# A change to a kernel

A Trainium2 kernel in raw Bass. Each change is traced through the code before it is run; then its result is given, and at the end why.

## The inputs

From the reference program:

~~~python
kernel_name = 'mk_xattn_ffn_d1_seqx_r8_e2d1ea'
~~~

The reference program's inputs, by name, type and shape:

~~~text
x: float32 [4, 256, 128]
ctx_768: float32 [4, 1601, 96]
L0_xattn_Wq: float32 [128, 512]
L0_xattn_Wk: float32 [96, 512]
L0_xattn_Wv: float32 [96, 512]
L0_xattn_Wo: float32 [512, 128]
L0_xattn_bo: float32 [128]
L0_ffn_router_w: float32 [128, 8]
L0_ffn_router_b: float32 [8]
L0_ffn_sw1: float32 [128, 256]
L0_ffn_sb1: float32 [256]
L0_ffn_sw2: float32 [256, 128]
L0_ffn_sb2: float32 [128]
L0_ffn_rw1: float32 [8, 128, 256]
L0_ffn_rb1: float32 [8, 256]
L0_ffn_rw2: float32 [8, 256, 128]
L0_ffn_rb2: float32 [8, 128]
~~~

## The kernel

This version passes the check below.

~~~python
from contextlib import ExitStack
import concourse.bass as bass
from concourse import mybir
P = 128
WARM = 22
TOP = 2
RING = 3
LAG = 2
MOST = 2
LEAD = 1.8
ALU = mybir.AluOpType
ACT = mybir.ActivationFunctionType
F32 = mybir.dt.float32
F32R = mybir.dt.float32r
AX = mybir.AxisListType
LN_EPS = 1e-5
def key_units(chunks):
    return [list(range(c, min(c + 2, chunks))) for c in range(0, chunks, 2)]
COST = {"max": 1.3, "v": 1.2, "turn": 2.4, "g": 2.4, "shift": 1.2, "y": 1.0, "yt": 6.0, "xt": 1.5, "sums": 4.5,
        "router": 2.0, "wrow": 1.0, "v0": 0.0, "stats": 2.0, "normal": 1.0,
        "xn": 2.4, "rank": 5.0}
def plan(batches, pairs, chunks, heads_per_pair, tiles, blocks, halves, experts):
    units = key_units(chunks)
    n_units = len(units)
    turns = [("turn", b, g) for b in range(batches) for g in range((chunks + 3) // 4)]
    per_batch = len(turns) // batches
    order = [(b, p) for b in range(batches) for p in range(pairs)]
    tasks = turns[:2] + [("g", 0, 0)] + turns[2:per_batch]
    n_v0 = 0
    late = []
    for n, (b, p) in enumerate(order):
        maxima = [("max", b, p, i, t, k) for i in range(heads_per_pair) for t in range(tiles)
                  for k in range(blocks)]
        put = dict(late)
        if n == 1:
            put.update({4: ("stats", 1), 8: ("stats", 2), 12: ("normal", 1)})
        if n == 2:
            put.update({3: ("stats", 3), 5: ("normal", 2), 7: ("xn", 0), 9: ("normal", 3), 11: ("xn", 1)})
        if n + 1 < len(order):
            nb, np_ = order[n + 1]
            if np_ == 0:
                for g in range(per_batch):
                    put[5 + 2 * g] = turns[nb * per_batch + g]
            put[len(maxima) - 3] = ("g", nb, np_)
        for m, task in enumerate(maxima):
            tasks.append(task)
            if n == 0 and m % 2 and n_v0 < chunks:
                tasks.append(("v0", n_v0))
                n_v0 += 1
            if m in put:
                tasks.append(put[m])
        late = [(2, ("shift", b, p))]
        if n == 0:
            rest = [("v0", c) for c in range(n_v0, chunks)]
            tasks += rest[:2] + [("shift", b, p)] + rest[2:]
            start = len(tasks)
            late = []
        if n + 1 == len(order):
            tasks.append(("shift", b, p))
    last_of = {t: n + 1 for n, t in enumerate(tasks)}
    main, held = [], []
    for b, p in order:
        q = order[order.index((b, p)) - 1] if (b, p) != (0, 0) else None
        for u, unit in enumerate(units):
            for j, c in enumerate(unit):
                if p == 0 and b:
                    main.append(("ring", ("v", b, c)))
                main.append(("scores", (b, p, u, j)))
            held += [("values", (b, p, u, j)) for j in range(len(unit))]
            if u % 2:
                main += held[:-4]
                held = held[-4:]
            elif u == n_units - 1:
                main += held[:4]
                held = held[4:]
            if q and u == 1:
                main.append(("take", q))
            if (b, p) == order[-1]:
                main += [("w2", e) for e in range(experts) if e * n_units // experts == u]
            if q and u == 2:
                main.append(("ring", ("sums",) + q))
            if q and q[1] == pairs - 1 and u in (4, 5, 6):
                main.append((("ring", ("y", q[0])), ("ring", ("yt", q[0])), ("norm", q[0]))[u - 4])
            if q and q[1] == 0 and q[0] and u == 0:
                main.append(("ring", ("xt", q[0] - 1)))
            if q and q[1] == 0 and q[0] and q[0] % (batches // halves) == 0:
                h = q[0] * halves // batches - 1
                if u in (3, 4, 6):
                    main += {3: [("ring", ("router", h)), ("exp", h)], 4: [("rank", h), ("best", h)],
                             6: [("ring", ("wrow", h))]}[u]
    main += held + [("take", order[-1])]
    def cost(x):
        return COST[x[1][0]] if x[0] == "ring" else COST.get(x[0], 0.0)
    steps = sum(kind == "scores" for kind, _ in main)
    spread = steps * (batches * pairs - LEAD) / (batches * pairs)
    total = sum(COST[t[0]] for t in tasks[start:]) + sum(cost(x) for x in main)
    def event(task):
        return (task[0], task[1]) if task[0] in ("v0", "stats", "normal") else ("ring", task)
    out, done, step, spent, last = [event(t) for t in tasks[:start]], start, 0, 0.0, None
    for x in main:
        kind, w = x
        if kind == "scores":
            step += 1
        if kind == "scores" or kind == "values" and last != "values":
            need = last_of[("shift", w[0], w[1])] if kind == "scores" else 0
            put = 0
            while done < len(tasks) and (done < need or put < MOST and spent + COST[tasks[done][0]] / 2 < total * step / spread):
                out.append(event(tasks[done]))
                spent += COST[tasks[done][0]]
                done += 1
                put += 1
        out.append(x)
        spent += cost(x)
        last = kind
    return out
def plan_experts(experts, chunks, halves, last_pair):
    b = last_pair[0]
    between = {0: [("ring", ("sums",) + last_pair)], 1: [("ring", ("y", b))], 2: [("ring", ("yt", b))],
               3: [("norm", b)], 4: [("ring", ("xt", b))], 5: [("ring", ("router", halves - 1))],
               6: [("exp", halves - 1)], 7: [("rank", halves - 1)], 8: [("best", halves - 1)]}
    out, n, waiting = [], 0, []
    for h in range(halves):
        for turn, e in enumerate([experts] + list(range(experts))):
            if e < experts:
                out.append(("ring", ("spread", h, e)))
            new = list(range(n, n + chunks))
            out += [("first", i) for i in new]
            out += [("weigh", i) for i in new if e < experts]
            out += [("split", i) for i in new]
            waiting.append(new)
            if len(waiting) > LAG:
                out += [("second", i) for i in waiting.pop(0)]
            if h and turn == LAG - 1:
                out.append(("out", h - 1))
            if h and turn == LAG:
                out.append(("back", h - 1))
            if h == 0:
                out += between.get(turn, [])
            if h == 1 and turn == 0:
                out.append(("ring", ("wrow", halves - 1)))
            n += chunks
    return (out + [("second", i) for new in waiting for i in new]
            + [("out", halves - 1), ("back", halves - 1)])
def build(nc, x, ctx_768, Wq, Wk, Wv, Wo, bo, router_w, router_b, sw1, sb1, sw2, sb2, rw1, rb1, rw2, rb2, out):
    B, S, D = x.shape
    L, C = ctx_768.shape[1:]
    INNER = Wq.shape[1]
    E, _, H = rw1.shape
    DH = 64
    HEADS = INNER // DH
    PAIRS = HEADS // 2
    T = S // P
    NT = B * T
    FULL = L // P
    REST = L - FULL * P
    CH = FULL + 1
    UNITS = key_units(CH)
    NU = len(UNITS)
    ROWC = C
    BLOCKS = 4
    BW = -(-L // BLOCKS)
    BW += BW % 2
    SCALE = float(DH) ** -0.5
    NE = E + 1
    HK = H // P
    HALF = 512
    NHALF = B * S // HALF
    TH = HALF // P
    WLO = 32
    assert D == P and 2 * DH == P and 0 < REST <= P and C + 1 <= P
    steps = plan(B, PAIRS, CH, 2, T, BLOCKS, NHALF, NE) + plan_experts(E, HK, NHALF, (B - 1, PAIRS - 1))
    ring_no = {w: k for k, w in enumerate(w for kind, w in steps if kind == "ring")}
    def turn_columns(g):
        return 4 * g * P, min(4 * g * P + 4 * P, L)
    def unit_no(b, p, u):
        return (b * PAIRS + p) * NU + u
    with ExitStack() as ctx:
        def sb(name, shape, dt=F32):
            return ctx.enter_context(nc.sbuf_tensor(name, shape, dt))
        def sem(name):
            return ctx.enter_context(nc.semaphore(name))
        ident = sb("ident", [P, P])
        x_sb = sb("x_sb", [P, NT, D])
        x1 = sb("x1", [P, NT, D])
        xn = sb("xn", [P, NT, D])
        stats = sb("stats", [P, NT, 6])
        mv = sb("mv", [P, NT, 2])
        veps = sb("veps", [P, NT])
        rstd = sb("rstd", [P, NT])
        neg_half = sb("neg_half", [P, NT])
        xnT_hi = sb("xnT_hi", [P, B * S], F32R)
        xnT_lo = sb("xnT_lo", [P, B * S], F32R)
        ctx_raw = sb("ctx_raw", [P, 2, CH, C])
        ctxT_hi_all = sb("ctxT_hi", [P, 2, L], F32R)
        ctxT_lo_all = sb("ctxT_lo", [P, 2, L], F32R)
        ctxT_hi, ctxT_lo = ctxT_hi_all[0:C + 1], ctxT_lo_all[0:C]
        v_sb = sb("v_sb", [P, CH, INNER])
        g_hi_all = sb("g_hi", [P, 2, HEADS, S], F32R)
        g_lo_all = sb("g_lo", [P, 2, HEADS, S], F32R)
        g_hi, g_lo = g_hi_all[0:C + 1], g_lo_all[0:C]
        early = sb("early", [P, 2, INNER])
        wq_sb = early[:, 0, :]
        wk_sb = early[0:C, 1, :]
        wv_hi = sb("wv_hi", [C, INNER], F32R)
        wv_lo = sb("wv_lo", [C, INNER], F32R)
        m_all = sb("m", [D, 2, HEADS, C], F32R)
        m_hi, m_lo = m_all[:, 0], m_all[:, 1]
        wo_sb = sb("wo_sb", [P, PAIRS, D])
        maxes = sb("maxes", [P, 2, 2 * T, BLOCKS])
        neg_max = sb("neg_max", [P, 2, 2 * T, C + 1])
        probs = sb("probs", [P, 4, 2, 2 * S])
        wv_sb = probs[0:C, 2, 0, :]
        wqT = probs[:, 3, 0, :].rearrange("p (c d) -> p c d", c=PAIRS)
        wkT = probs[:, 3, 1, 0:PAIRS * C].rearrange("p (c d) -> p c d", c=PAIRS)
        work = sb("work", [P, 2, 2 * PAIRS * S])
        psum_keys = work[:, 0, :].rearrange("p (a b c) -> p a b c", a=2, b=2)
        ones = sb("ones", [P, DH])
        rden = sb("rden", [P, S])
        o_raw = sb("o_raw", [P, S])
        oT = work[:, 1, :].rearrange("p (a b c) -> p a b c", a=2, b=PAIRS)
        yT = sb("yT", [P, S])
        freed = sb("freed", [1, 1])
        bias_rows = sb("bias_rows", [NE * HK + 1, P])
        biasT = sb("biasT", [P, NE * HK + 1])
        w1_sb = work[:].rearrange("p a b -> p (a b)")[:, 0:NE * H].rearrange("p (e h) -> p e h", e=NE)
        w1_hi = sb("w1_hi", [D, NE, H], F32R)
        w1_lo = sb("w1_lo", [D, NE, H], F32R)
        w2_hi = sb("w2_hi", [P, NE, HK, D], F32R)
        w2_sb = ctx_raw[:].rearrange("p a b c -> p (a b c)")[:, 0:NE * HK * D].rearrange(
            "p (e k d) -> p e k d", e=NE, k=HK)
        rw_sb = sb("rw_sb", [D, E])
        rw_hi = sb("rw_hi", [D, E], F32R)
        rw_lo = sb("rw_lo", [D, E], F32R)
        rb_sb = sb("rb_sb", [P, E])
        b2_rows = sb("b2_rows", [P, D])
        select = sb("select", [P, E], F32R)
        selectf = sb("selectf", [P, E])
        before = sb("before", [P, E, E])
        logit = sb("logit", [P, TH, E])
        lmax = sb("lmax", [P, TH])
        lexp = sb("lexp", [P, TH, E])
        lsum = sb("lsum", [P, TH])
        rsum = sb("rsum", [P, TH])
        rprob = sb("rprob", [P, TH, E])
        beats = sb("beats", [P, TH, E, E])
        ties = sb("ties", [P, TH, E, E])
        rank = sb("rank", [P, TH, E])
        weight = sb("weight", [P, TH, E])
        wrow = early[:].rearrange("p a b -> p (a b)").rearrange("p (t r) -> p t r", t=NT)
        wT = sb("wT", [P, B * S], F32R)
        w_hi = sb("w_hi", [P, TH, E], F32R)
        outT = xn[:].rearrange("p (h t) d -> p h (t d)", h=NHALF)
        out_sb = x_sb
        hid = probs[:, 0:2, :, :].rearrange("p a b c -> p (a b) c")
        hid_w = probs[:, 2:4, :, :].rearrange("p a b c -> p (a b) c")
        hid_hi, hid_lo = (t[:].rearrange("p a h s -> p (a h s)").rearrange("p (n c) -> p n c", c=HALF)
                          for t in (g_hi_all, g_lo_all))
        SPLITS = hid_hi.shape[1]
        def w2_lo(e):
            per = L // (HK * D)
            t = (ctxT_hi_all, ctxT_lo_all)[e // per]
            return t[:, B % 2, e % per * HK * D:(e % per + 1) * HK * D].rearrange("p (k d) -> p k d", k=HK)
        ps = ctx.enter_context(nc.psum_tensor("ps", [P, 8, 512], F32))
        def s_bank(n, c):
            return ps[:, 2 * (n % 2) + c, :]
        def ring(k):
            return ps[:, 4 + k % RING, :]
        o_bank = ps[:, 4 + RING, 0:S]
        HB = 3
        def out_bank(h):
            return ps[:, (7, 3)[h % 2], :]
        s_wqk, s_x0, s_x, s_wv = sem("loaded_wqk"), sem("loaded_x0"), sem("loaded_x"), sem("loaded_wv")
        s_ctx = [sem(f"loaded_ctx{b}") for b in range(B)]
        s_wo, s_bias, s_w1, s_w2 = sem("loaded_wo"), sem("loaded_bias"), sem("loaded_w1"), sem("loaded_w2")
        s_rw, s_b2 = sem("loaded_router"), sem("loaded_b2")
        pool_done = sem("pool_done")
        consts_ready = sem("consts_ready")
        w_split = sem("w_split")
        rstd_ready = sem("rstd_ready")
        var_ready = sem("var_ready")
        dve_done = sem("dve_done")
        setup_filled = sem("setup_filled")
        setup_taken = sem("setup_taken")
        xn_ready = sem("xn_ready")
        s_bias_turned = sem("bias_turned")
        ring_filled = sem("ring_filled")
        ring_taken = sem("ring_taken")
        max_ready = sem("max_ready")
        scores_ready = sem("scores_ready")
        probs_ready = sem("probs_ready")
        values_done = sem("values_done")
        summed = sem("summed")
        sums_ready = sem("sums_ready")
        o_raw_ready = sem("o_raw_ready")
        o_taken = sem("o_taken")
        v0_filled, v0_taken = sem("v0_filled"), sem("v0_taken")
        first_ready = sem("first_ready")
        turn_hi = sem("turn_hi")
        logit_ready, lexp_ready, w_ready = sem("logit_ready"), sem("lexp_ready"), sem("w_ready")
        h_ready, hid_ready, hidw_ready = sem("h_ready"), sem("hid_ready"), sem("hidw_ready")
        hid_hi_ready, hid_lo_ready = sem("hid_hi_ready"), sem("hid_lo_ready")
        w2_split = sem("w2_split")
        w2_done = sem("w2_done")
        outT_taken = sem("outT_taken")
        back_filled, out_ready, s_out = sem("back_filled"), sem("out_ready"), sem("stored")
        def activations(n):
            return (hid if items[n][1] == E else hid_w)[:, n % 4, :]
        def m_parts(i):
            hp = PAIRS // 2
            hi, lo = (m.rearrange("p (a two) c -> p two a c", two=2)[:, :, i * hp:(i + 1) * hp, :]
                      for m in (m_hi, m_lo))
            return hi, lo, ps[:, (2, 0)[i]:(4, 2)[i], 0:hp * C].rearrange("p two (a c) -> p two a c", a=hp)
        block = ctx.enter_context(nc.Block())
        items = [(h, e, k) for h in range(NHALF) for e in [E] + list(range(E)) for k in range(HK)]
        NI = len(items)
        LAST_LO = NI - HK
        weighed, count = {}, 0
        for n, (h, e, k) in enumerate(items):
            count += e < E
            weighed[n] = count
        LAST_UNIT = B * PAIRS * NU
        LAST_PAIR = (B - 1, PAIRS - 1)
        assert (LAST_UNIT - 1) % 4 == 3
        def add_probabilities(ops, engine, then_own, w):
            b, p, u, _ = w
            n, pair = unit_no(b, p, u), b * PAIRS + p
            acc = psum_keys[:, pair % 2]
            if u == 0:
                return
            engine.wait_ge(summed, pair * (NU - 1) + u - 1)
            engine.wait_ge(probs_ready, n + 1)
            pr = probs[:, n % 4]
            if u == 1:
                if pair >= 2:
                    engine.wait_ge(ring_filled, ring_no[("sums",) + divmod(pair - 2, PAIRS)] + 1)
                ops.tensor_tensor(acc, probs[:, (n - 1) % 4], pr, ALU.add).then_inc(summed, 1)
            elif u < NU - 1:
                ops.tensor_tensor(acc, acc, pr, ALU.add).then_inc(summed, 1)
            else:
                then_own(ops.tensor_tensor(acc[:, 0], acc[:, 0], acc[:, 1], ALU.add))
                ops.tensor_tensor(acc[0:REST, 0], acc[0:REST, 0], pr[0:REST, 0], ALU.add).then_inc(summed, 1)
        @block.sync
        def _(sp):
            sp.dma_start(wq_sb[:], Wq).then_inc(s_wqk, 16)
            sp.dma_start(wk_sb[:], Wk).then_inc(s_wqk, 16)
            for b in range(B):
                if b >= 2:
                    sp.wait_ge(ring_taken, ring_no[("turn", b - 2, (CH + 3) // 4 - 1)] + 1)
                sp.dma_start(ctx_raw[:, b % 2, 0:FULL, :],
                             ctx_768[b, 0:FULL * P].rearrange("(p j) d -> p j d", j=FULL)).then_inc(s_ctx[b], 16)
                sp.dma_start(ctx_raw[0:REST, b % 2, FULL, :], ctx_768[b, FULL * P:L]).then_inc(s_ctx[b], 16)
                if b == 0:
                    sp.dma_start(wv_sb, Wv).then_inc(s_wv, 16)
                    sp.dma_start(w1_sb[:, 0:E], rw1.rearrange("e d h -> d e h")).then_inc(s_w1, 16)
                    sp.dma_start(w1_sb[:, E], sw1).then_inc(s_w1, 16)
                    sp.dma_start(rw_sb[:], router_w).then_inc(s_rw, 16)
                    sp.dma_start(rb_sb[:], router_b.rearrange("(o e) -> o e", o=1).to_broadcast([P, E])
                                 ).then_inc(s_rw, 16)
                    sp.dma_start(bias_rows[0:E * HK], rb1.rearrange("e (k p) -> (e k) p", p=P)).then_inc(s_bias, 16)
                    sp.dma_start(bias_rows[E * HK:NE * HK], sb1.rearrange("(k p) -> k p", p=P)).then_inc(s_bias, 16)
                    sp.dma_start(bias_rows[NE * HK:NE * HK + 1], bo.rearrange("(k p) -> k p", p=P)
                                 ).then_inc(s_bias, 16)
                if b == 1:
                    sp.dma_start(wo_sb[:], Wo.rearrange("(c p) d -> p c d", p=P)).then_inc(s_wo, 16)
                    sp.wait_ge(pool_done, 4)
                    sp.dma_start(b2_rows[0:E], rb2).then_inc(s_b2, 16)
                    sp.dma_start(b2_rows[WLO:WLO + E], rb2).then_inc(s_b2, 16)
                    sp.dma_start(b2_rows[E:E + 1], sb2.rearrange("(o d) -> o d", o=1)).then_inc(s_b2, 16)
            sp.wait_ge(ring_taken, ring_no[("turn", B - 1, (CH + 3) // 4 - 1)] + 1)
            sp.dma_start(w2_sb[:, 0:E], rw2.rearrange("e (k p) d -> p e k d", p=P)).then_inc(s_w2, 16)
            sp.dma_start(w2_sb[:, E], sw2.rearrange("(k p) d -> p k d", p=P)).then_inc(s_w2, 16)
            for h in range(NHALF):
                sp.wait_ge(out_ready, h + 1)
                bb = HALF // S
                sp.dma_start(out[h * bb:(h + 1) * bb].rearrange("b (p j) d -> p b (j d)", j=T),
                             out_sb[:, h * TH:(h + 1) * TH, :].rearrange("p (b j) d -> p b (j d)", j=T)
                             ).then_inc(s_out, 16)
            sp.wait_ge(s_out, 16 * NHALF)
        @block.gpsimd
        def _(pool):
            g = nc.gpsimd
            done = [0]
            def own(ins):
                done[0] += 1
                ins.then_inc(pool_done, 1)
            def then_own(ins):
                own(ins)
                pool.wait_ge(pool_done, done[0])
            def inverse_roots(tiles, round_no):
                pool.wait_ge(var_ready, round_no)
                g.tensor_tensor(rstd[:, tiles], veps[:, tiles], neg_half[:, tiles], ALU.pow).then_inc(rstd_ready, 1)
            own(g.memset(ones[:], 1.0))
            own(g.memset(neg_half[:], -0.5))
            then_own(g.memset(ident[:], 0.0))
            g.affine_select(out=ident[:], in_=ident[:], compare_op=ALU.not_equal, fill=1.0, base=0,
                            pattern=[[-1, P]], channel_multiplier=1).then_inc(consts_ready, 1)
            for ap, value in ((b2_rows, 0.0), (neg_max, 0.0), (selectf, 0.0)):
                own(g.memset(ap[:], value))
            then_own(g.memset(before[:], 1.0))
            inverse_roots(slice(0, T), 1)
            pool.wait_ge(s_wv, 16)
            then_own(g.tensor_copy(wv_hi[:], wv_sb))
            g.tensor_tensor(wv_lo[:], wv_sb, wv_hi[:].bitcast(F32), ALU.subtract).then_inc(w_split, 1)
            for base in (0, -WLO):
                then_own(g.affine_select(out=selectf[:], in_=selectf[:], compare_op=ALU.not_equal, fill=1.0,
                                         base=base, pattern=[[-1, E]], channel_multiplier=1))
            g.tensor_copy(select[:], selectf[:]).then_inc(consts_ready, 1)
            g.affine_select(out=before[:], in_=before[:], compare_op=ALU.is_gt, fill=0.0, base=0,
                            pattern=[[1, E], [-1, E]], channel_multiplier=0).then_inc(consts_ready, 1)
            pool.wait_ge(consts_ready, 3)
            g.memset(ctxT_hi[C:C + 1, :, :].bitcast(F32), 1.0).then_inc(consts_ready, 1)
            pool.wait_ge(consts_ready, 4)
            pool.wait_ge(s_w1, 32)
            pool.wait_ge(s_rw, 32)
            own(g.tensor_copy(w1_hi[:], w1_sb))
            then_own(g.tensor_copy(rw_hi[:], rw_sb[:]))
            g.tensor_tensor(w1_lo[:], w1_sb, w1_hi[:].bitcast(F32), ALU.subtract).then_inc(w_split, 1)
            g.tensor_tensor(rw_lo[:], rw_sb[:], rw_hi[:].bitcast(F32), ALU.subtract).then_inc(w_split, 1)
            pool.wait_ge(w_split, 3)
            for kind, w in steps:
                if kind == "stats":
                    inverse_roots(slice(w * T, w * T + T), w + 1)
                if kind == "ring" and w[0] == "yt":
                    inverse_roots(slice(w[1] * T, w[1] * T + T), B + w[1] + 1)
                if kind == "split":
                    if w >= LAST_LO:
                        continue
                    pool.wait_ge(hid_hi_ready, w + 1)
                    if w >= SPLITS:
                        pool.wait_ge(w2_done, w - SPLITS + 1)
                    g.tensor_tensor(hid_lo[:, w % SPLITS, :], activations(w), hid_hi[:, w % SPLITS, :].bitcast(F32),
                                    ALU.subtract).then_inc(hid_lo_ready, 1)
                if kind != "scores" or w[3]:
                    continue
                if w[:2] != LAST_PAIR:
                    add_probabilities(g, pool, then_own, w)
        @block.scalar
        def _(act):
            xv = x_sb[:].rearrange("p (b j) d -> p b (j d)", j=T)
            xd = x.rearrange("b (p j) d -> p b (j d)", j=T)
            act.dma_start(xv[:, 0:1], xd[:, 0:1]).then_inc(s_x0, 16)
            act.dma_start(xv[:, 1:B], xd[:, 1:B]).then_inc(s_x, 16)
            act.wait_ge(setup_filled, 1)
            nc.scalar.copy(wqT, ps[:, 0, :].rearrange("p (c d) -> p c d", c=PAIRS)).then_inc(first_ready, 1)
            act.wait_ge(setup_filled, 2)
            nc.scalar.copy(wkT, ps[:, 1, 0:PAIRS * C].rearrange("p (c d) -> p c d", c=PAIRS)
                           ).then_inc(first_ready, 1)
            act.wait_ge(setup_filled, 4)
            hi, _, src = m_parts(1)
            nc.scalar.copy(hi, src).then_inc(first_ready, 1)
            for kind, w in steps:
                if kind == "ring" and w[0] == "turn" and w[1] == 0:
                    act.wait_ge(ring_filled, ring_no[w] + 1)
                    c0, c1 = turn_columns(w[2])
                    nc.scalar.copy(ctxT_hi[0:C, 0, c0:c1], ring(ring_no[w])[0:C, 0:c1 - c0]).then_inc(turn_hi, 1)
                elif kind == "v0":
                    rows = P if w < FULL else REST
                    act.wait_ge(v0_filled, w + 1)
                    nc.scalar.copy(v_sb[0:rows, w, :], ps[0:rows, w % 4, :]).then_inc(v0_taken, 1)
                elif kind == "scores" and w[3] == 0:
                    n, u = unit_no(*w[:3]), w[2]
                    act.wait_ge(scores_ready, n + 1)
                    if n == 2:
                        act.wait_ge(w_split, 1)
                    if n >= 4:
                        act.wait_ge(values_done, n - 3)
                        pair, uu = (n - 4) // NU, (n - 4) % NU
                        act.wait_ge(summed, pair * (NU - 1) + max(uu, 1))
                    wide = len(UNITS[u])
                    rows = P if wide == 2 else REST
                    s = ps[0:rows, 2 * (n % 2):2 * (n % 2) + wide, :]
                    nc.scalar.activation(probs[0:rows, n % 4, 0:wide, :], s, ACT.Exp,
                                         scale=SCALE).then_inc(probs_ready, 1)
                elif kind == "take":
                    pair = w[0] * PAIRS + w[1]
                    act.wait_ge(values_done, NU * (pair + 1))
                    if pair:
                        act.wait_ge(o_taken, pair)
                    nc.scalar.copy(o_raw[:], o_bank).then_inc(o_raw_ready, 1)
                elif kind == "exp":
                    act.wait_ge(logit_ready, w + 1)
                    nc.scalar.activation(lexp[:], logit[:], ACT.Exp).then_inc(lexp_ready, 1)
                elif kind == "first":
                    n, e, k = w, items[w][1], items[w][2]
                    act.wait_ge(h_ready, n + 1)
                    if n == 0:
                        act.wait_ge(s_bias_turned, 1)
                        act.wait_ge(values_done, LAST_UNIT - 1)
                        act.wait_ge(summed, B * PAIRS * (NU - 1) - 2)
                    if n >= 4:
                        if items[n - 4][1] == E:
                            act.wait_ge(hid_lo_ready, n - 3)
                        else:
                            act.wait_ge(hidw_ready, weighed[n - 4])
                    c = e * HK + k
                    nc.scalar.activation(hid[:, n % 4, :], ps[:, n % HB, :], ACT.Gelu,
                                         bias=biasT[:, c:c + 1]).then_inc(hid_ready, 1)
        @block.vector
        def _(dve):
            v = nc.vector
            count = [0]
            def then_own(ins):
                count[0] += 1
                ins.then_inc(dve_done, 1)
                dve.wait_ge(dve_done, count[0])
            def halves(hi, lo, src, signal):
                then_own(v.tensor_copy(hi, src))
                v.tensor_tensor(lo, src, hi.bitcast(F32), ALU.subtract).then_inc(signal, 1)
            def moments(src, tiles):
                for t in tiles:
                    ins = v.bn_stats(stats[:, t, :], src[:, t, :])
                then_own(ins)
                for t in tiles:
                    ins = v.bn_aggr(mv[:, t, :], stats[:, t, :])
                then_own(ins)
                ts = slice(tiles[0], tiles[-1] + 1)
                v.tensor_scalar(veps[:, ts], mv[:, ts, 1], LN_EPS, None, ALU.add).then_inc(var_ready, 1)
            def normal(src, tiles, round_no):
                dve.wait_ge(rstd_ready, round_no)
                for t in tiles:
                    ins = v.tensor_scalar(xn[:, t, :], src[:, t, :], mv[:, t, 0:1], rstd[:, t:t + 1],
                                          ALU.subtract, ALU.mult)
                ins.then_inc(xn_ready, 1)
            dve.wait_ge(s_x0, 16)
            moments(x_sb, range(T))
            normal(x_sb, range(T), 1)
            dve.wait_ge(setup_filled, 3)
            halves(*m_parts(0), setup_taken)
            dve.wait_ge(setup_filled, 5)
            halves(xnT_hi[:, 0:S], xnT_lo[:, 0:S], ps[:, 7, 0:S], setup_taken)
            dve.wait_ge(first_ready, 3)
            hi, lo, src = m_parts(1)
            v.tensor_tensor(lo, src, hi.bitcast(F32), ALU.subtract).then_inc(setup_taken, 1)
            for kind, w in steps:
                if kind == "scores" and w[:2] == LAST_PAIR and w[3] == 0:
                    add_probabilities(v, dve, then_own, w)
                if kind == "ring":
                    k = ring_no[w]
                    src = ring(k)
                    dve.wait_ge(ring_filled, k + 1)
                    b = w[1]
                    if w[0] == "xn":
                        t0 = T + 4 * b
                        t1 = min(t0 + 4, NT)
                        if b == 1:
                            v.tensor_copy(biasT[:], src[:, P * (t1 - t0):P * (t1 - t0) + NE * HK + 1]
                                          ).then_inc(s_bias_turned, 1)
                        halves(xnT_hi[:, t0 * P:t1 * P], xnT_lo[:, t0 * P:t1 * P], src[:, 0:(t1 - t0) * P], ring_taken)
                    elif w[0] == "turn":
                        c0, c1 = turn_columns(w[2])
                        if w[2] == 0 and b >= 2:
                            dve.wait_ge(scores_ready, unit_no(b - 2, PAIRS - 1, NU - 1) + 1)
                        if b == 0:
                            dve.wait_ge(turn_hi, w[2] + 1)
                            v.tensor_tensor(ctxT_lo[:, 0, c0:c1], src[0:C, 0:c1 - c0],
                                            ctxT_hi[0:C, 0, c0:c1].bitcast(F32), ALU.subtract
                                            ).then_inc(ring_taken, 1)
                            continue
                        halves(ctxT_hi[0:C, b % 2, c0:c1], ctxT_lo[:, b % 2, c0:c1], src[0:C, 0:c1 - c0], ring_taken)
                    elif w[0] == "g":
                        hs = slice(2 * w[2], 2 * w[2] + 2)
                        gv = src[0:C, :].rearrange("p (h s) -> p h s", h=2)
                        halves(g_hi[0:C, b % 2, hs, :], g_lo[:, b % 2, hs, :], gv, ring_taken)
                    elif w[0] == "v":
                        c = w[2]
                        rows = P if c < FULL else REST
                        if b >= 1:
                            dve.wait_ge(values_done, unit_no(b - 1, PAIRS - 1, c // 2) + 1)
                        v.tensor_copy(v_sb[0:rows, c, :], src[0:rows, :]).then_inc(ring_taken, 1)
                    elif w[0] == "max":
                        _, b, p, i, t, blk = w
                        v.tensor_reduce(maxes[:, p % 2, i * T + t, blk:blk + 1], src[:, 0:BW], AX.X,
                                        ALU.max).then_inc(ring_taken, 1)
                        if (i, t, blk) == (1, T - 1, BLOCKS - 1):
                            dve.wait_ge(ring_taken, k + 1)
                            v.tensor_reduce(neg_max[:, p % 2, :, C], maxes[:, p % 2, :, :], AX.X, ALU.max,
                                            negate=True).then_inc(max_ready, 1)
                    elif w[0] == "shift":
                        p = w[2]
                        v.tensor_copy(g_hi[C:C + 1, b % 2, 2 * p:2 * p + 2, :],
                                      src[C:C + 1, :].rearrange("p (h s) -> p h s", h=2)).then_inc(ring_taken, 1)
                    elif w[0] == "sums":
                        pair = b * PAIRS + w[2]
                        if pair:
                            dve.wait_ge(o_taken, pair)
                        v.reciprocal(rden[:], src[:, 0:S]).then_inc(ring_taken, 1)
                        dve.wait_ge(ring_taken, k + 1)
                        dve.wait_ge(o_raw_ready, pair + 1)
                        v.tensor_tensor(oT[:, b % 2, w[2], :], o_raw[:], rden[:], ALU.mult).then_inc(o_taken, 1)
                    elif w[0] == "y":
                        v.tensor_scalar(yT[:], src[:, 0:S], biasT[:, NE * HK:NE * HK + 1], None,
                                        ALU.add).then_inc(ring_taken, 1)
                    elif w[0] == "yt":
                        tiles = range(b * T, (b + 1) * T)
                        v.tensor_tensor(x1[:, b * T:(b + 1) * T, :], src[:, 0:T * D].rearrange("p (t d) -> p t d", t=T),
                                        x_sb[:, b * T:(b + 1) * T, :], ALU.add).then_inc(ring_taken, 1)
                        dve.wait_ge(ring_taken, k + 1)
                        moments(x1, tiles)
                    elif w[0] == "xt":
                        halves(xnT_hi[:, b * S:(b + 1) * S], xnT_lo[:, b * S:(b + 1) * S], src[:, 0:S], ring_taken)
                    elif w[0] == "router":
                        if b == 0:
                            dve.wait_ge(s_rw, 32)
                            then_own(v.memset(wrow, 0.0))
                        then_own(v.tensor_tensor(logit[:], src[:, 0:TH * E].rearrange("p (t e) -> p t e", e=E),
                                                 rb_sb[:].unsqueeze(1).to_broadcast([P, TH, E]), ALU.add))
                        then_own(v.tensor_reduce(lmax[:], logit[:], AX.X, ALU.max))
                        v.tensor_tensor(logit[:], logit[:], lmax[:].unsqueeze(2).to_broadcast([P, TH, E]),
                                        ALU.subtract).then_inc(logit_ready, 1)
                        dve.wait_ge(logit_ready, b + 1)
                        v.memset(freed[:], 0.0).then_inc(ring_taken, 1)
                    elif w[0] == "wrow":
                        v.tensor_copy(wT[:, b * HALF:(b + 1) * HALF], src).then_inc(ring_taken, 1)
                elif kind == "norm":
                    normal(x1, range(w * T, (w + 1) * T), B + w + 1)
                elif kind == "rank":
                    dve.wait_ge(lexp_ready, w + 1)
                    then_own(v.tensor_reduce(lsum[:], lexp[:], AX.X, ALU.add))
                    then_own(v.reciprocal(rsum[:], lsum[:]))
                    then_own(v.tensor_tensor(rprob[:], lexp[:], rsum[:].unsqueeze(2).to_broadcast([P, TH, E]),
                                             ALU.mult))
                    dve.wait_ge(consts_ready, 3)
                    for t in range(TH):
                        of_j = rprob[:, t, :].unsqueeze(1).to_broadcast([P, E, E])
                        of_e = rprob[:, t, :].unsqueeze(2).to_broadcast([P, E, E])
                        v.tensor_tensor(beats[:, t], of_j, of_e, ALU.is_gt)
                        ins = v.tensor_tensor(ties[:, t], of_j, of_e, ALU.is_equal)
                    then_own(ins)
                elif kind == "best":
                    then_own(v.tensor_tensor(ties[:], ties[:], before[:].unsqueeze(1).to_broadcast([P, TH, E, E]),
                                             ALU.mult))
                    then_own(v.tensor_tensor(beats[:], beats[:], ties[:], ALU.add))
                    then_own(v.tensor_reduce(rank[:], beats[:], AX.X, ALU.add))
                    then_own(v.scalar_tensor_tensor(weight[:], rank[:], float(TOP), rprob[:], ALU.is_lt, ALU.mult))
                    then_own(v.tensor_copy(w_hi[:], weight[:]))
                    hi = w_hi[:].bitcast(F32)
                    wr = wrow[:, w * TH:(w + 1) * TH, :]
                    v.tensor_copy(wr[:, :, 0:E], hi)
                    v.tensor_tensor(wr[:, :, WLO:WLO + E], weight[:], hi, ALU.subtract)
                    v.memset(wr[:, :, E:E + 1], 1.0).then_inc(w_ready, 1)
                elif kind == "stats":
                    dve.wait_ge(s_x, 16)
                    moments(x_sb, range(w * T, w * T + T))
                elif kind == "normal":
                    normal(x_sb, range(w * T, w * T + T), w + 1)
                elif kind == "weigh":
                    n, (h, e, k) = w, items[w]
                    dve.wait_ge(hid_ready, n + 1)
                    dve.wait_ge(ring_filled, ring_no[("spread", h, e)] + 1)
                    if weighed[n] == 1:
                        dve.wait_ge(values_done, LAST_UNIT)
                        dve.wait_ge(summed, B * PAIRS * (NU - 1))
                    if n >= 4:
                        dve.wait_ge(hid_lo_ready, n - 3)
                    ins = v.tensor_tensor(hid_w[:, n % 4, :], ring(ring_no[("spread", h, e)]), hid[:, n % 4, :],
                                          ALU.mult)
                    ins.then_inc(hidw_ready, 1)
                    if k == HK - 1:
                        dve.wait_ge(hidw_ready, weighed[n])
                        v.memset(freed[:], 0.0).then_inc(ring_taken, 1)
                elif kind == "split":
                    n, e = w, items[w][1]
                    if n == 0:
                        dve.wait_ge(scores_ready, LAST_UNIT)
                    if n >= SPLITS:
                        dve.wait_ge(w2_done, n - SPLITS + 1)
                    if e == E:
                        dve.wait_ge(hid_ready, n + 1)
                    else:
                        dve.wait_ge(hidw_ready, weighed[n])
                    v.tensor_copy(hid_hi[:, n % SPLITS, :], activations(n)).then_inc(hid_hi_ready, 1)
                    if n >= LAST_LO:
                        dve.wait_ge(hid_hi_ready, n + 1)
                        if n == LAST_LO:
                            dve.wait_ge(hid_lo_ready, n)
                        v.tensor_tensor(hid_lo[:, n % SPLITS, :], activations(n),
                                        hid_hi[:, n % SPLITS, :].bitcast(F32), ALU.subtract
                                        ).then_inc(hid_lo_ready, 1)
                elif kind == "w2":
                    if w == 0:
                        dve.wait_ge(s_w2, 32)
                        dve.wait_ge(scores_ready, unit_no(B - 1, 0, 0))
                    halves(w2_hi[:, w], w2_lo(w), w2_sb[:, w], w2_split)
                elif kind == "out":
                    dve.wait_ge(w2_done, NI // NHALF * (w + 1))
                    v.tensor_copy(outT[:, w, :], out_bank(w)).then_inc(outT_taken, 1)
                elif kind == "back":
                    dve.wait_ge(back_filled, w + 1)
                    v.tensor_tensor(out_sb[:, w * TH:(w + 1) * TH, :],
                                    out_bank(w).rearrange("p (t d) -> p t d", t=TH),
                                    x1[:, w * TH:(w + 1) * TH, :], ALU.add).then_inc(out_ready, 1)
        @block.tensor
        def _(pe):
            mm, turn = nc.tensor.matmul, nc.tensor.transpose
            idr = ident[:]
            def three(dst, a_hi, a_lo, b_hi, b_lo, start=True, stop=True):
                mm(dst, a_hi, b_hi, start=start, stop=False)
                mm(dst, a_hi, b_lo, start=False, stop=False)
                return mm(dst, a_lo, b_hi, start=False, stop=stop)
            pe.wait_ge(pool_done, 1)
            for _ in range(WARM):
                mm(ps[0:DH, 4, 0:DH], ones[:], ones[:], start=True, stop=True)
            pe.wait_ge(consts_ready, 1)
            pe.wait_ge(s_wqk, 32)
            for c in range(PAIRS):
                ins = turn(ps[:, 0, c * D:(c + 1) * D], wq_sb[:, c * P:(c + 1) * P], idr)
            ins.then_inc(setup_filled, 1)
            for c in range(PAIRS):
                ins = turn(ps[:, 1, c * C:(c + 1) * C], wk_sb[:, c * P:(c + 1) * P], idr[0:C, 0:C])
            ins.then_inc(setup_filled, 1)
            pe.wait_ge(first_ready, 2)
            for h in range(HEADS):
                r = DH * (h % 2)
                i, j = divmod(h, HEADS // 2)
                ins = mm(ps[:, (2, 0)[i] + h % 2, (j // 2) * C:(j // 2 + 1) * C], wqT[r:r + DH, h // 2, :],
                         wkT[r:r + DH, h // 2, :], start=True, stop=True)
                if h % (HEADS // 2) == HEADS // 2 - 1:
                    ins.then_inc(setup_filled, 1)
            pe.wait_ge(xn_ready, 1)
            for t in range(T):
                ins = turn(ps[:, 7, t * P:(t + 1) * P], xn[:, t, :], idr)
            ins.then_inc(setup_filled, 1)
            def ring_free(k):
                if k >= RING:
                    pe.wait_ge(ring_taken, k - RING + 1)
            for kind, w in steps:
                if kind == "ring":
                    k = ring_no[w]
                    dst = ring(k)
                    b = w[1]
                    ring_free(k)
                    if w[0] == "xn":
                        pe.wait_ge(xn_ready, 3 + b)
                        t0 = T + 4 * b
                        t1 = min(t0 + 4, NT)
                        for t in range(t0, t1):
                            ins = turn(dst[:, (t - t0) * P:(t - t0 + 1) * P], xn[:, t, :], idr)
                        if b == 1:
                            pe.wait_ge(s_bias, 48)
                            nb = NE * HK + 1
                            ins = turn(dst[:, (t1 - t0) * P:(t1 - t0) * P + nb], bias_rows[:, :], idr[0:nb, 0:nb])
                    elif w[0] == "turn":
                        if w[2] == 0:
                            pe.wait_ge(s_ctx[b], 32)
                        for c in range(4 * w[2], min(4 * w[2] + 4, CH)):
                            rows = P if c < FULL else REST
                            j = c - 4 * w[2]
                            ins = turn(dst[0:C, j * P:j * P + rows], ctx_raw[0:rows, b % 2, c, :],
                                       idr[0:rows, 0:rows])
                    elif w[0] == "g":
                        if b == 0:
                            pe.wait_ge(setup_taken, 2 if w[2] < PAIRS // 2 else 3)
                        if b and w[2] == 0:
                            pe.wait_ge(ring_taken, ring_no[("xn", 1)] + 1)
                        for i in range(2):
                            h = 2 * w[2] + i
                            q = slice(b * S, (b + 1) * S)
                            ins = three(dst[0:C, i * S:(i + 1) * S], m_hi[:, h, :], m_lo[:, h, :],
                                        xnT_hi[:, q], xnT_lo[:, q])
                    elif w[0] == "v":
                        c = w[2]
                        rows = P if c < FULL else REST
                        pe.wait_ge(w_split, 1)
                        pe.wait_ge(ring_taken, ring_no[("turn", b, c // 4)] + 1)
                        ks = slice(c * P, c * P + rows)
                        ins = three(dst[0:rows, :], ctxT_hi[0:C, b % 2, ks], ctxT_lo[:, b % 2, ks], wv_hi[:], wv_lo[:])
                    elif w[0] == "max":
                        _, b, p, i, t, blk = w
                        k0 = min(blk * BW, L - BW)
                        pe.wait_ge(ring_taken, max(ring_no[("g", b, p)],
                                                   ring_no[("turn", b, (k0 + BW - 1) // (4 * P))]) + 1)
                        ins = mm(dst[:, 0:BW], g_hi[0:C, b % 2, 2 * p + i, t * P:(t + 1) * P],
                                 ctxT_hi[0:C, b % 2, k0:k0 + BW], start=True, stop=True)
                    elif w[0] == "shift":
                        p = w[2]
                        pe.wait_ge(max_ready, b * PAIRS + p + 1)
                        for j in range(2 * T):
                            ins = turn(dst[0:C + 1, j * P:(j + 1) * P], neg_max[:, p % 2, j, :], idr)
                    elif w[0] == "sums":
                        pair = b * PAIRS + w[2]
                        pe.wait_ge(summed, (pair + 1) * (NU - 1))
                        for i in range(2):
                            ins = mm(dst[DH * i:DH * (i + 1), 0:S], ones[:, :],
                                     psum_keys[:, pair % 2, 0, i * S:(i + 1) * S], start=True, stop=True)
                    elif w[0] == "y":
                        pe.wait_ge(o_taken, (b + 1) * PAIRS)
                        pe.wait_ge(s_wo, 16)
                        for c in range(PAIRS):
                            ins = mm(dst[:, 0:S], wo_sb[:, c, :], oT[:, b % 2, c, :], start=(c == 0),
                                     stop=(c == PAIRS - 1))
                    elif w[0] == "yt":
                        pe.wait_ge(ring_taken, ring_no[("y", b)] + 1)
                        for t in range(T):
                            ins = turn(dst[:, t * D:(t + 1) * D], yT[:, t * P:(t + 1) * P], idr)
                    elif w[0] == "xt":
                        pe.wait_ge(xn_ready, B + b + 1)
                        for t in range(T):
                            ins = turn(dst[:, t * P:(t + 1) * P], xn[:, b * T + t, :], idr)
                    elif w[0] == "router":
                        pe.wait_ge(w_split, 3)
                        pe.wait_ge(ring_taken, ring_no[("xt", (b + 1) * B // NHALF - 1)] + 1)
                        for t in range(TH):
                            q = slice((b * TH + t) * P, (b * TH + t + 1) * P)
                            ins = three(dst[:, t * E:(t + 1) * E], xnT_hi[:, q], xnT_lo[:, q], rw_hi[:], rw_lo[:])
                    elif w[0] == "wrow":
                        pe.wait_ge(w_ready, b + 1)
                        for t in range(TH):
                            ins = turn(dst[:, t * P:(t + 1) * P], wrow[:, b * TH + t, :], idr)
                    elif w[0] == "spread":
                        h, e = w[1:]
                        pe.wait_ge(ring_taken, ring_no[("wrow", h)] + 1)
                        ins = mm(dst, select[:, e:e + 1].to_broadcast([P, P]), wT[:, h * HALF:(h + 1) * HALF],
                                 start=True, stop=True)
                    ins.then_inc(ring_filled, 1)
                elif kind == "scores":
                    b, p, u, j = w
                    n, c = unit_no(b, p, u), UNITS[u][j]
                    if n == 0 and j == 0:
                        pe.wait_ge(consts_ready, 4)
                        pe.wait_ge(v0_taken, CH)
                    if j == 0:
                        pe.wait_ge(ring_taken, ring_no[("shift", b, p)] + 1)
                        if n >= 2:
                            pe.wait_ge(probs_ready, n - 1)
                    rows = P if c < FULL else REST
                    ks = slice(c * P, c * P + rows)
                    dst = s_bank(n, j)[0:rows, :]
                    gh = g_hi[:, b % 2, 2 * p:2 * p + 2, :].rearrange("p h s -> p (h s)")
                    gl = g_lo[:, b % 2, 2 * p:2 * p + 2, :].rearrange("p h s -> p (h s)")
                    mm(dst, ctxT_hi[:, b % 2, ks], gh, start=True, stop=False)
                    mm(dst, ctxT_hi[0:C, b % 2, ks], gl, start=False, stop=False)
                    ins = mm(dst, ctxT_lo[:, b % 2, ks], gh[0:C], start=False, stop=True)
                    if c == UNITS[u][-1]:
                        ins.then_inc(scores_ready, 1)
                elif kind == "values":
                    b, p, u, j = w
                    n, pair, c = unit_no(b, p, u), b * PAIRS + p, UNITS[u][j]
                    if j == 0:
                        pe.wait_ge(probs_ready, n + 1)
                        if u == 0 and pair:
                            pe.wait_ge(o_raw_ready, pair)
                    rows = P if c < FULL else REST
                    if p == 0 and b:
                        pe.wait_ge(ring_taken, ring_no[("v", b, c)] + 1)
                    for i in range(2):
                        h = 2 * p + i
                        ins = mm(o_bank[DH * i:DH * (i + 1), :], v_sb[0:rows, c, h * DH:(h + 1) * DH],
                                 probs[0:rows, n % 4, j, i * S:(i + 1) * S], start=(c == 0), stop=(c == CH - 1))
                    if c == UNITS[u][-1]:
                        ins.then_inc(values_done, 1)
                elif kind == "v0":
                    c = w
                    rows = P if c < FULL else REST
                    pe.wait_ge(w_split, 1)
                    pe.wait_ge(ring_taken, ring_no[("turn", 0, c // 4)] + 1)
                    if c == 0:
                        pe.wait_ge(setup_taken, 3)
                    if c >= 4:
                        pe.wait_ge(v0_taken, c - 3)
                    ks = slice(c * P, c * P + rows)
                    three(ps[0:rows, c % 4, :], ctxT_hi[0:C, 0, ks], ctxT_lo[:, 0, ks], wv_hi[:], wv_lo[:]
                          ).then_inc(v0_filled, 1)
                elif kind == "first":
                    n, (h, e, k) = w, items[w]
                    if n == 0:
                        pe.wait_ge(probs_ready, LAST_UNIT)
                        pe.wait_ge(w_split, 3)
                    if n >= HB:
                        pe.wait_ge(hid_ready, n - HB + 1)
                    pe.wait_ge(ring_taken, ring_no[("xt", (h + 1) * B // NHALF - 1)] + 1)
                    q = slice(h * HALF, (h + 1) * HALF)
                    ks = slice(k * P, (k + 1) * P)
                    three(ps[:, n % HB, :], w1_hi[:, e, ks], w1_lo[:, e, ks], xnT_hi[:, q], xnT_lo[:, q]
                          ).then_inc(h_ready, 1)
                elif kind == "second":
                    n, (h, e, k) = w, items[w]
                    per = NI // NHALF
                    acc = out_bank(h)
                    if n % per == 0:
                        pe.wait_ge(o_raw_ready, B * PAIRS)
                        pe.wait_ge(s_b2, 48)
                        pe.wait_ge(w2_split, NE)
                        pe.wait_ge(ring_taken, ring_no[("wrow", h)] + 1)
                        mm(acc, b2_rows[:], wT[:, h * HALF:(h + 1) * HALF].bitcast(F32), start=True, stop=False)
                    pe.wait_ge(hid_lo_ready, n + 1)
                    three(acc, w2_hi[:, e, k, :], w2_lo(e)[:, k, :], hid_hi[:, n % SPLITS, :],
                          hid_lo[:, n % SPLITS, :], start=False, stop=(n % per == per - 1)).then_inc(w2_done, 1)
                elif kind == "back":
                    pe.wait_ge(outT_taken, w + 1)
                    for t in range(TH):
                        ins = turn(out_bank(w)[:, t * P:(t + 1) * P], outT[:, w, t * P:(t + 1) * P], idr)
                    ins.then_inc(back_filled, 1)
_INS = ["x", "ctx_768", "L0_xattn_Wq", "L0_xattn_Wk", "L0_xattn_Wv", "L0_xattn_Wo", "L0_xattn_bo",
        "L0_ffn_router_w", "L0_ffn_router_b", "L0_ffn_sw1", "L0_ffn_sb1", "L0_ffn_sw2", "L0_ffn_sb2",
        "L0_ffn_rw1", "L0_ffn_rb1", "L0_ffn_rw2", "L0_ffn_rb2"]
def kernel(**inputs):
    import numpy as _np
    import concourse.bacc as _bacc
    from concourse import mybir as _mybir
    from concourse.bass_utils import run_bass_kernel_spmd as _run
    nc = _bacc.Bacc("TRN2", target_bir_lowering=False, num_devices=1)
    arrays, args = {}, []
    for name in _INS:
        a = _np.ascontiguousarray(inputs[name])
        arrays[f"in_{name}_dram"] = a
        args.append(nc.dram_tensor(f"in_{name}_dram", a.shape, _mybir.dt.from_np(a.dtype), kind="ExternalInput").ap())
    shape = inputs["x"].shape
    out = nc.dram_tensor("out_0_dram", shape, _mybir.dt.from_np(_np.dtype("float32")), kind="ExternalOutput").ap()
    build(nc, *args, out)
    r = _run(nc, [arrays], core_ids=[0])
    return r.results[0]["out_0_dram"]
~~~

## The check

Each version is built for the chip and then run in the instruction-level simulator with its race detector on. The run must end, and the outputs must be finite and agree with the reference within bounds. A version can fail by a data race, a semaphore race, a deadlock, NaN or inf, wrong values, a read of memory that it has not written, or a refusal by the build. The simulator fills memory that was never written with NaN and refuses most reads of bytes that still belong to an earlier tile.

## Change 1, to the kernel above

~~~diff
--- before.py
+++ after.py
@@ -115,9 +115,10 @@
     return out
 def plan_experts(experts, chunks, halves, last_pair):
     b = last_pair[0]
-    between = {0: [("ring", ("sums",) + last_pair)], 1: [("ring", ("y", b))], 2: [("ring", ("yt", b))],
-               3: [("norm", b)], 4: [("ring", ("xt", b))], 5: [("ring", ("router", halves - 1))],
-               6: [("exp", halves - 1)], 7: [("rank", halves - 1)], 8: [("best", halves - 1)]}
+    last = halves - 1
+    amid = {2: [("ring", ("y", b))], 4: [("ring", ("xt", b))], 5: [("ring", ("router", last))]}
+    behind = {0: [("ring", ("sums",) + last_pair)], 2: [("ring", ("yt", b))], 3: [("norm", b)],
+              5: [("exp", last)], 6: [("rank", last)], 7: [("best", last)]}
     out, n, waiting = [], 0, []
     for h in range(halves):
         for turn, e in enumerate([experts] + list(range(experts))):
@@ -126,6 +127,10 @@
             new = list(range(n, n + chunks))
             out += [("first", i) for i in new]
             out += [("weigh", i) for i in new if e < experts]
+            if h == 0:
+                out += amid.get(turn, [])
+            if h == 1 and turn == 0:
+                out.append(("ring", ("wrow", last)))
             out += [("split", i) for i in new]
             waiting.append(new)
             if len(waiting) > LAG:
@@ -135,9 +140,7 @@
             if h and turn == LAG:
                 out.append(("back", h - 1))
             if h == 0:
-                out += between.get(turn, [])
-            if h == 1 and turn == 0:
-                out.append(("ring", ("wrow", halves - 1)))
+                out += behind.get(turn, [])
             n += chunks
     return (out + [("second", i) for new in waiting for i in new]
             + [("out", halves - 1), ("back", halves - 1)])
~~~

### Trace

1. The diff, hunk by hunk.
 - Hunk 1 replaces `between` with `amid` (y at turn 2, xt at 4, router at 5) and `behind` (sums at 0, yt at 2, norm at 3, exp at 5, rank at 6, best at 7). It touches the order of the ring slots in banks 4 to 6, `yT`, `x1`, `xn`, `xnT`, `logit`, `lexp`, `wrow`, and their semaphores.
 - Hunk 2 places the `amid` items and `("ring", ("wrow", last))` after the `weigh` items and before the `split` items.
 - Hunk 3 removes the old `wrow` placement and places the `behind` items after `second`, `out` and `back`.
 - No engine body changes. Every wait formula stays, and `ring_no` is recomputed from the new list.

2. Sizes. `wrow` splits 2*INNER by NT into 128-wide rows for a 128-column transpose. B=4, S=256, T=2, INNER=512, NT=8 fit this; then PAIRS=4, NHALF=2, TH=4. The old key 8 needs nine turns, so E=8. HK=2 serves as the worked size. `SPLITS` is 2*8*256/512 = 8. All new keys lie in 0..7, so no event is lost.

3. New order for h=0, with a as the ring number of the last sums.
 - Turn 0: first 0,1; split 0,1; sums (a).
 - Turn 1: spread(0,0) (a+1); first, weigh and split 2,3.
 - Turn 2: spread(0,1) (a+2); first, weigh 4,5; y (a+3); split 4,5; second 0,1; yt (a+4).
 - Turn 3: spread (a+5); items 6,7; second 2,3; norm.
 - Turn 4: spread (a+6); first, weigh 8,9; xt (a+7); split 8,9; second 4,5.
 - Turn 5: spread (a+8); first, weigh 10,11; router (a+9); split; second; exp.
 - Turns 6 to 8: spreads a+10, a+11, a+12, with rank behind 6 and best behind 7.
 - h=1 turn 0: first 18,19; wrow (a+13); split 18,19; second 14,15. Turn 1 starts with spread(1,0) (a+14).

4. Can a slot be refilled before it is read? `ring_free` waits for `ring_taken >= k - RING + 1`. For y this is a+1, meaning sums is taken; for xt it is a+5, meaning yt is taken; for wrow it is a+11, meaning the spread at a+10 is released. `ring_taken` rises only on DVE. A spread is released by the `freed` memset at its last weigh, which precedes the amid ring item in the list. The increments therefore stay in ring order. The memset also follows `dve.wait_ge(hidw_ready, weighed[n])`, so the bank has been read. Banks are not shared early.

5. Does y at turn 2 have its inputs? PE waits `o_taken >= (b+1)*PAIRS` = 16. The sixteenth increment comes from sums behind turn 0, which DVE handles before spread(0,0). Its `o_raw_ready` wait is met by the final take in `plan`. DVE takes y before split 4, and PE's yt waits `ring_taken >= a+4` after second 0,1. Those seconds need `hid_lo_ready` 1 and 2, which Pool produces from `hid_hi_ready` 1 and 2 at turn 0. No cycle forms.

6. Is yt, behind split 4,5, safe for the Pool engine? Pool meets split 4 and 5, then `inverse_roots` with `var_ready` 8. DVE does split 4 and 5, then yt with `moments`, which raises `var_ready`. The orders match. Norm at turn 3 waits `rstd_ready` 8 after split 6,7 on DVE, and Pool has served the root before it reaches split 6. `mv`, `veps` and `rstd` for tiles 6,7 have no other writer in between.

7. Does xt read finished `xn`? PE waits `xn_ready >= B+b+1` = 8, the increment on the last norm instruction. PE reaches it after first 8,9, which need `hid_ready` 6 and 7. DVE meets xt after norm and weigh 8,9. The `outT` alias of `xn` is first written at out 0, h=1 turn 1, after xt was taken. The xt write covers `xnT` columns 768..1023, while the h=0 firsts read 0..511. The h=1 firsts wait for `ring_no[("xt", 3)] + 1`.

8. Could an amid item on PE close a loop with split's back-pressure? DVE split n waits `w2_done >= n - 7` from n=8. Split 8 at turn 4 needs second 0, issued in PE turn 2. Split 16,17 need seconds 8,9 from PE turn 6. Each is two turns behind, so PE halted at a turn-t amid item never withholds a second needed by DVE to reach that item. Weigh n waits `hid_lo_ready` n-3, and Pool's matching split n-4 needs still older seconds.

9. Router and exp. PE's router waits for xt taken, a+8, already passed by DVE at turn 4. DVE weigh 10,11 needs `hid_ready` 12, and ACT produces that before its exp. DVE then raises `logit_ready` to 2, which exp waits for. DVE continues with split 10,11 and turn 6; weigh 12 needs ACT's first 12, which comes after exp, which needs only the router already done. Exp overwriting `lexp` is safe: `rank` of half 0 finished its read under `then_own` before the second `logit_ready`.

10. Rank behind turn 6 waits `lexp_ready` 2, and exp precedes it on ACT. Best behind turn 7 uses `beats`, `ties` and `rprob`; turn-7 weigh and split instructions do not write these. Rank ends with `then_own(ins)`, so best's read is ordered even though other DVE work lies between. `logit`, `weight` and `w_hi` are overwritten only on DVE, after completed waits.

11. The moved wrow. PE waits `w_ready >= 2`, from best at turn 7, and reads `wrow` tiles 4..7. On DVE the copy to `wT[:, 512:1024]` sits before split 18, and PE's wrow needs no h=1 split. First 18 and 19 only need `hid_ready` 16 and 17 and xt. The pending h=0 spreads and bias matmul use columns 0..511 of `wT`. Spread(1,0) and second 18 each wait for wrow taken, a+14. This also closes.

12. New DVE neighbours. After a weigh memset of `freed`, y writes `yT`, xt writes `xnT`, and router writes `logit`; none reads a result still lacking a wait. The DRAIN does not make a same-engine read-after-write safe, as the Trainium skill's VectorE page says. The split following an amid item still waits `hidw_ready >= weighed[n]`, or `hid_ready` for the shared expert, before reading its activation. `halves` waits between its two parts, and yt waits `ring_taken >= k+1` before reading `x1`.

13. Weighing. The order is legal at the first, middle and final moved events, and no operand or allocation changed. The riskiest new access is PE's xt transpose of `xn`, now issued before second 4,5 and only shortly after norm; `pe.wait_ge(xn_ready, B + b + 1)` closes it. The most plausible deadlock was PE at wrow against split's `w2_done`; the two-turn distance rules it out. The forecast is a pass.

Verdict before the run: it passes the check (chance of passing: 93 in 100).

### Result

The version passed the check.

## Why change 1 passed

A near version failed with a data race:

~~~text
PsumBankConflict: PSUM bank conflict (core 0): PE WRITE(ps) and the earlier DVE READ(ps) both use PSUM bank 5, partitions 0-31, and nothing orders them: the earlier instruction is DVE instruction #579 and engine PE is only synchronized with DVE instructions through #577.
Prior Instruction I-2421 : DVE TensorTensor wait:S[hid_lo_ready]>=8 out=[dt.float32@probs_set+3584:[[4096, 128], [1, 512]]] in=[dt.float32@ps_set+2560:[[4096, 128], [1, 512]], dt.float32@probs_set+1536:[[4096, 128], [1, 512]]] op=AluOpType.mult  update:S[hidw_ready]++1
[cut]
~~~

From that version to this one:

~~~diff
--- before.py
+++ after.py
@@ -127,9 +127,9 @@
             new = list(range(n, n + chunks))
             out += [("first", i) for i in new]
+            out += [("weigh", i) for i in new if e < experts]
             if h == 0:
                 out += amid.get(turn, [])
             if h == 1 and turn == 0:
                 out.append(("ring", ("wrow", last)))
-            out += [("weigh", i) for i in new if e < experts]
             out += [("split", i) for i in new]
             waiting.append(new)
~~~

The place where it could most easily break is the ring count. `ring_free` makes PE wait for `ring_taken >= k - RING + 1`, a plain count, so DVE must release slots in ring order. Here `weigh`, whose last trip ends in the `freed` memset, stands before the `amid` items.

With the trace's numbering and two items per turn, turn 5 holds the spread at a+8 and the router at a+9. DVE releases them in that order. The spread at a+11, in the same bank as a+8, needs count a+9, which here means that a+8 has been read.

The near version put `amid` before `weigh`. The router's memset then raised the count to a+9 while weigh 10 and 11 were unread. Its message fits: offset 2560 is bank 5, and `hid_lo_ready>=8` with offset 3584 in `probs` is item 11. The PE writer is not shown; it is likely the spread at a+11.

Turns 2 and 4 were likely covered even there: yt waits for `ring_no[("y", b)] + 1`, and the router for xt's number plus one, before any reuse of the bank. The deciding rule is in the code: a count names a slot only if increments follow slot order. The message shows the unordered pair.

On a chip. No chip run of this version is shown, and a pass in the simulator leaves that open.

The trace in hindsight. Step 4 decided it: it says that the spread's memset "precedes the amid ring item in the list" and that increments stay in ring order, which is the property the near version lacked. Step 13 names the xt transpose as the riskiest access; the near version's run points instead to the router beside its spread at turn 5, which step 4 covers only by its general argument. The item and offset in the message agree with two items per turn, which step 2 took as a worked size. The pass settles for the simulator the deadlock doubt in step 8 and the early read of `xn` in step 7.

To carry over. When ring work is moved around a consumer that releases its slot late, check that the consumer's engine still raises the shared count in ring order, and test each later writer of the same bank against that count.
